# A change to a kernel

A Trainium2 kernel in raw Bass. Each change is traced through the code before it is run; then its result is given, and at the end why.

## The inputs

From the reference program:

~~~python
kernel_name = 'mk_perceiver_d2_seqx_r2_b53e89'
~~~

The reference program's inputs, by name, type and shape:

~~~text
x: float32 [32, 32, 512]
ctx_1024: float32 [32, 257, 512]
L0_attn_w_qkv: float32 [1536, 512]
L0_attn_w_proj: float32 [512, 512]
L0_attn_q_norm_w: float32 [32]
L0_attn_k_norm_w: float32 [32]
L0_ffn_gate_w: float32 [512, 32]
L0_ffn_gate_b: float32 [32]
L0_ffn_w1: float32 [32, 512, 2048]
L0_ffn_b1: float32 [32, 2048]
L0_ffn_w2: float32 [32, 2048, 512]
L0_ffn_b2: float32 [32, 512]
L1_xattn_Wq: float32 [512, 512]
L1_xattn_bq: float32 [512]
L1_xattn_Wk: float32 [512, 512]
L1_xattn_bk: float32 [512]
L1_xattn_Wv: float32 [512, 512]
L1_xattn_bv: float32 [512]
L1_xattn_Wo: float32 [512, 512]
L1_xattn_bo: float32 [512]
L1_attn_norm_g: float32 [512]
L1_attn_norm_b: float32 [512]
L1_attn_qw: float32 [512, 512]
L1_attn_kw: float32 [512, 512]
L1_attn_vw: float32 [512, 512]
L1_attn_ow: float32 [512, 512]
L1_attn_ob: float32 [512]
L1_attn_ffn_norm_g: float32 [512]
L1_attn_ffn_norm_b: float32 [512]
L1_attn_w1: float32 [1024, 512]
L1_attn_b1: float32 [1024]
L1_attn_w2: float32 [512, 1024]
L1_attn_b2: float32 [512]
L1_ffn_w_freq_real: float32 [512, 512]
L1_ffn_w_freq_imag: float32 [512, 512]
L1_ffn_bias: float32 [512]
~~~

## The kernel

This version passes the check below. Parts that the changes do not touch are left out, as marked.

~~~python
import numpy as np
from contextlib import ExitStack
import concourse.bass as bass
from concourse import mybir
B, T, D = 32, 32, 512
S = 257
P = 128
NT = B * T // P
NB = P // T
H, DH = 16, 32
HG, HQ = 4, 4
KD = D // P
# ... lines 13 to 19 left out
F2 = 2 * D
# ... lines 21 to 28 left out
class Steps:
    def __init__(self, eng, sem):
        self.eng, self.sem, self.base, self.per, self.i, self.k = eng, sem, 0, 0, None, 0
    def loop(self, i, per, first):
        self.base += self.k - first * per
        self.i, self.per, self.k = i, per, 0
    def leave(self, end):
        assert self.k == self.per, f"the loop's turn has {self.k} steps, not {self.per}"
        self.base += end * self.per
        self.i, self.k = None, 0
    def step(self, ins):
        ins.then_inc(self.sem, 1)
        self.k += 1
        at = self.base + self.k
        self.eng.wait_ge(self.sem, at if self.i is None else self.i * self.per + at)
def weave(main, side, after):
    left = list(after)
    for n, _ in enumerate(main):
# ... lines 47 to 50 left out
    for _ in side:
        raise AssertionError("a piece is left")
def run(stage):
    for _ in stage:
        pass
def interleave(order, **stages):
    for key in order:
        if key in stages:
            next(stages[key], None)
    for key, stage in stages.items():
        for _ in stage:
            raise AssertionError(f"a piece of {key} is left")
def perceiver_kernel(nc, x, ctx, ctxT, wqkv0T, wproj0T, qkw, qkw_sw, cosT, sinS, gate_w, gate_b,
# ... lines 64 to 67 left out
    with ExitStack() as st:
        def sem(name):
            return st.enter_context(nc.semaphore(name))
        WORDS = 53160
        arena = st.enter_context(nc.sbuf_tensor("arena", [P, WORDS], fp32))
        ps = st.enter_context(nc.psum_tensor("ps", [P, 8, 512], fp32))
# ... lines 74 to 88 left out
            def take(self, *dims):
                n = int(np.prod(dims))
                assert self.at + n <= self.end, (dims, self.at + n - self.end)
                self.at += n
                return view(self.at - n, *dims)
        keep = Region(0, WORDS)
        x_sb = keep.take(NT, D)
        xhat = keep.take(NT, D)
        M_sb = keep.take(KD, D)
        id_sb, tri_sb, ones_sb, gones_sb = (keep.take(P) for _ in range(4))
# ... lines 99 to 104 left out
        half_sb = keep.take(2 * H)
        xn, xnT = keep.take(D), keep.take(KD, P)
        RW = KD * F
        ring_off = [[keep.at + (2 * a + b) * RW for b in range(2)] for a in range(2)]
        w1_sb = [view(ring_off[s][0], KD, F) for s in range(2)]
        w2_sb = [view(ring_off[s][1], FT, D) for s in range(2)]
# ... lines 111 to 113 left out
        C_sb, S_sb, N_sb, Wr_sb, Wi_sb, ATr, ATi = (rM.take(KD, D) for _ in range(7))
        rA = Region(ring_off[1][0], RW)
        wqkv0_sb, wproj0_sb = rA.take(KD, 3 * D), rA.take(KD, D)
        rA = Region(ring_off[1][1], RW)
        ctx_sb = rA.take(NB, SJ, D)
        CW, SW = rA.take(2, DH), rA.take(2, DH)
        cos_sb, sin_sb, qkw_sb, qkws_sb = rA.take(DH), rA.take(DH), rA.take(2, DH), rA.take(2, DH)
        W = Region(work_off, work_size)
        ctxT_sb = W.take(NB, KD, SC * SJ)
        rA = Region(ring_off[0][0], 2 * RW)
# ... lines 124 to 130 stand in the diff
        sA, pA, pT = rA.take(H, T), rA.take(H, T), rA.take(H, T)
        mxA, sumA, rsA = rA.take(H), rA.take(H), rA.take(H)
        PTb = rA.take(H, P)
        oTA = rA.take(KD, P)
        W = Region(work_off, work_size)
        prob, t_a, t_b, oh1, oh2, cnt = (W.take(NT, E) for _ in range(6))
        off_sb = W.take(NT, E)
        pm1, pm2, rv1, rv2, rv3 = (W.take(NT) for _ in range(5))
        kk, pos, val, gidx, sidx = (W.take(2, NT) for _ in range(5))
        W = Region(work_off, work_size)
        hT = [W.take(FT, CAP) for _ in range(2)]
        xeT = [W.take(KD, CAPP) for _ in range(2)]
        y_sb = [W.take(D) for _ in range(2)]
        b2_sb = [W.take(D) for _ in range(2)]
        xe_sb = [W.take(D) for _ in range(2)]
        zeros = view(ring_off[1][0], 4, D)
        yg = view(ring_off[1][1], 2 * NT, D)
        rC = Region(ring_off[0][0], RW)
        WkT_sb, WvT_sb, WqT_sb, WoT_sb = (rC.take(KD, D) for _ in range(4))
        rC = Region(ring_off[0][1], RW)
        wqkv1_sb, ow_sb = rC.take(KD, 3 * D), rC.take(KD, D)
        rC = Region(ring_off[1][0], RW)
        fw1_sb, fw2_sb = rC.take(KD, F2), rC.take(FT2, D)
        W = Region(work_off, work_size)
        ctxT_c = W.take(2, KD, SC * SJ)
        PTd = W.take(H, P)
        bv_sb, bo_sb, ob_sb, fb2_sb, fbias_sb = (W.take(D) for _ in range(5))
        decay_sb = W.take(H, T)
        bq_sb, bk_sb, gng_sb, gnb_sb, fng_sb, fnb_sb = (W.take(KD) for _ in range(6))
        fb1_sb = W.take(FT2)
        gs, gvar = W.take(2 * H), W.take(H)
        gm, g2, grs = (W.take(H) for _ in range(3))
# ... lines 163 to 165 left out
        v_c, P_c, PT_c, kT_c = rC.take(SJ, D), rC.take(HG, S), rC.take(SJ, HG * P), rC.take(KD, S)
        mxc, nmx, smc, rsc = (rC.take(HG) for _ in range(4))
        oTc = rC.take(D)
        rC = Region(NT * D, NT * D)
        r1, t1, x2 = (rC.take(D) for _ in range(3))
        qTs = t1.rearrange("p (k t) -> p k t", k=KD)
        qk1 = rC.take(2, D)
        hT2 = qk1.rearrange("p a (f t) -> p (a f) t", t=P)
        qkT1, v1 = rC.take(2, KD, P), rC.take(D)
        oT1 = v1
        consts_in, x_in, dft_in, wA_in, wC_in, b1_in = (sem(n) for n in (
            "consts_in", "x_in", "dft_in", "wA_in", "wC_in", "b1_in"))
# ... lines 178 to 184 stand in the diff
            "x1_ps", "g_rdy", "hA_rdy", "hTA_ps", "hTA_rdy", "gated_ps"))
        qkv_ps, sq_rdy, vA_rdy, ms_rdy, rs_rdy, qkr_rdy = (sem(n) for n in (
            "qkv_ps", "sq_rdy", "vA_rdy", "ms_rdy", "rs_rdy", "qkr_rdy"))
        qkT_ps, qkT_rdy, s_ps, sA_rdy, pA_rdy, PTb_rdy, oTA_ps, oTA_rdy, proj_ps, gate_ps, lg_rdy, bd_zero = (sem(n) for n in (
            "qkT_ps", "qkT_rdy", "s_ps", "sA_rdy", "pA_rdy", "PTb_rdy", "oTA_ps", "oTA_rdy", "proj_ps", "gate_ps", "lg_rdy", "bd_zero"))
        pr_sub, pr_exp, oh_rdy, cnt_ps, idx_rdy, scattered = (sem(n) for n in (
            "pr_sub", "pr_exp", "oh_rdy", "cnt_ps", "idx_rdy", "scattered"))
        w1_in, w2_in, b2_in, xe_in, y_stored = ([sem(f"{n}{s}") for s in range(2)] for n in (
            "w1_in", "w2_in", "b2_in", "xe_in", "y_stored"))
        xeT_ps, xeT_rdy, h_ps, hb_rdy, hT_rdy, y_ps, y_rdy = (sem(n) for n in (
            "xeT_ps", "xeT_rdy", "h_ps", "hb_rdy", "hT_rdy", "y_ps", "y_rdy"))
        gathered, moe_added = sem("gathered"), sem("moe_added")
        ctxc_in = [sem(f"ctxc_in{s}") for s in range(2)]
        q_ps, Qbd_rdy, k_ps, k_ev, sc_ps, nmx_rdy, exp_c, pn_rdy, v_ps, v_ev, pt_ps, pt_ev, pv_ps, oT_c = (
            sem(n) for n in ("q_ps", "Qbd_rdy", "k_ps", "k_ev", "sc_ps", "nmx_rdy", "exp_c", "pn_rdy",
                             "v_ps", "v_ev", "pt_ps", "pt_ev", "pv_ps", "oT_c"))
        wo_ps, gs_rdy, gst_ps, gv_rdy, grs_rdy = (sem(n) for n in (
            "wo_ps", "gs_rdy", "gst_ps", "gv_rdy", "grs_rdy"))
        qkv1_ps, ssq_rdy, ssc_rdy, nrm_rdy, v1_rdy, q1_rdy, k1_rdy, qkT1_ps, qkT1_rdy, st_ps, PTd_rdy = (
            sem(n) for n in ("qkv1_ps", "ssq_rdy", "ssc_rdy", "nrm_rdy", "v1_rdy", "q1_rdy", "k1_rdy",
                             "qkT1_ps", "qkT1_rdy", "st_ps", "PTd_rdy"))
        oT1_ps, oT1_rdy, ow_ps, f1_ps, f1_rdy, f2_ps, spec_ps, out_rdy, stored = (sem(n) for n in (
            "oT1_ps", "oT1_rdy", "ow_ps", "f1_ps", "f1_rdy", "f2_ps", "spec_ps", "out_rdy", "stored"))
        SCALE = DH ** -0.5
        N_CONST = 8
        WA, WC = 6, 20
# ... lines 211 to 217 stand in the diff
        def bV(j): return (4, 0, 1)[j]
        def bT(j): return (2, 3, 4)[j]
        def bK(m): return m
# ... lines 221 to 223 left out
        def wait(eng, s, value):
            if not (isinstance(value, int) and value <= 0):
                eng.wait_ge(s, value)
# ... lines 227 to 243 stand in the diff
                keys0()
            weave(cross(0, True), head(1), PLAN_C[N_TAIL:])
            with eng.Fori(1, NT - 1) as i:
                if my is not None:
                    my.loop(i, per, 1)
                weave(cross(i, True), chain(tail(i - 1), head(i + 1)), PLAN_C)
            if my is not None:
                my.leave(NT - 1)
            weave(cross(NT - 1, False), tail(NT - 2), PLAN_C[:N_TAIL])
            run(tail(NT - 1))
        block = st.enter_context(nc.Block())
        @block.sync
        def _(sp):
# ... lines 257 to 262 left out
            sp.dma_start(x_sb, x.rearrange("(i p) d -> p i d", p=P)).then_inc(x_in, 16)
# ... lines 264 to 286 left out
            with sp.Fori(1, NT) as i:
# ... lines 288 to 291 left out
            def load_expert(e, s, i):
                def after(sm, value):
                    wait(sp, sm, value)
# ... lines 295 to 298 left out
            def load_rows(e, s):
                wait(sp, xeT_ps, e - 1)
                sp.dma_start(xe_sb[s][0:CAP, :], xe_dram[bass.ts(e, CAP), :]).then_inc(xe_in[s], 16)
                wait(sp, y_rdy, e - 1)
# ... lines 303 to 311 left out
            with sp.Fori(1, E // 2) as i:
# ... lines 313 to 319 left out
            for dst, src in ((WkT_sb, rows(WkT)), (WvT_sb, rows(WvT)), (WqT_sb, rows(WqT)),
                             (bq_sb, bq), (bk_sb, bk), (bv_sb, bv.partition_broadcast(P)),
                             (WoT_sb, rows(WoT)), (bo_sb, bo.partition_broadcast(P)),
                             (wqkv1_sb, rows(wqkv1T)), (gng_sb, gng), (gnb_sb, gnb),
                             (decay_sb, decay), (ow_sb, rows(owT)), (ob_sb, ob.partition_broadcast(P)),
                             (fng_sb, fng), (fnb_sb, fnb), (fb1_sb, fb1),
# ... lines 326 to 341 left out
            def store(i):
                sp.wait_ge(out_rdy, i + 1)
                sp.dma_start(out[bass.ts(i, P), :], x_sb[:, bass.ds(i, 1), :].rearrange("p a d -> p (a d)")
                             ).then_inc(stored, 16)
            tile_c(0, True)
            with sp.Fori(1, NT - 1) as i:
# ... lines 348 to 354 left out
        def _(pool):
# ... lines 356 to 360 left out
                pool.tensor_tensor(dst, src, half_sb[:, 0:src.shape[-1]], ALU.pow).then_inc(done, 1)
            def norm_root(a, n):
                root(veps, rstd, ln_stats[a], n + 1, ln_rstd[a])
# ... lines 364 to 388 stand in the diff
                    pool.indirect_dma_start(
                        out=xe_dram, out_offset=bass.IndirectOffsetOnAxis(ap=uidx[:, 0, k, i:i + 1], axis=0),
                        in_=xhat[:, i, :], in_offset=None, bounds_check=E * CAP - 1, oob_is_err=False
# ... lines 392 to 395 left out
            with pool.Fori(0, E // 2) as i:
# ... lines 397 to 406 left out
            def head(i):
                norm_root(0, NT + i)
                yield
                yield
                yield
            def cross(i, more):
# ... lines 413 to 419 stand in the diff
                yield
                root(ssq, nrm, ssc_rdy, i + 1, nrm_rdy)
                yield
                for _ in range(5):
                    yield
                root(gvar, grs, gv_rdy, 2 * i + 2, grs_rdy)
# ... lines 426 to 432 stand in the diff
            phase_c(pool, head, cross, tail, None, None)
        @block.scalar
        def _(act):
            my = Steps(act, act_step)
            def xT_out(a, n, bank, gain=None, shift=None, dst=xnT):
                act.wait_ge(xT_ps[a], n + 1)
                if gain is None:
                    act.activation(dst, ps[:, bank, :].rearrange("p (k t) -> p k t", k=KD), ACT.Copy
                                   ).then_inc(xT_rdy[a], 1)
                    return
                for k in range(KD):
                    ins = act.activation(dst[:, k, :], ps[:, bank, k * P:(k + 1) * P], ACT.Identity,
                                         bias=shift[:, k:k + 1], scale=gain[:, k:k + 1])
                    if k == KD - 1:
                        ins.then_inc(xT_rdy[a], 1)
                    else:
                        my.step(ins)
# ... lines 450 to 452 left out
            for m in range(KD):
                act.wait_ge(m_ps, m + 1)
                act.activation(M_sb[:, m, :], ps[:, m, :], ACT.Copy, scale=1.0 / D).then_inc(m_sb, 1)
            def gated(i):
                yield
                xT_out(0, i, 0, dst=xnT0)
                yield
                act.wait_ge(x1_ps, i + 1)
                act.activation(g_sb, ps[:, 1, 0:S], ACT.Gelu_apprx_tanh).then_inc(g_rdy, 1)
                yield
                act.wait_ge(hTA_ps, i + 1)
                act.activation(hTA[0:SC, 0:2, :], ps[0:SC, 0, 0:2 * P].rearrange("p (j t) -> p j t", j=2), ACT.Copy
                               ).then_inc(hTA_rdy, 1)
# ... lines 466 to 478 stand in the diff
                yield
                act.wait_ge(qkT_ps, 2 * i + 1)
                act.activation(qT, ps[:, 3, :].rearrange("p (k t) -> p k t", k=KD), ACT.Copy
                               ).then_inc(qkT_rdy, 1)
                act.wait_ge(qkT_ps, 2 * i + 2)
                for q in range(HQ):
                    act.activation(Kbd[q4[q], :, :, q4[q]],
                                   ps[q4[q], 4, :].rearrange("p (g b t) -> p b g t", g=HG, b=NB), ACT.Copy
# ... lines 487 to 493 stand in the diff
                act.wait_ge(oTA_ps, i + 1)
# ... lines 495 to 505 stand in the diff
            def rows_out(e, s):
                act.wait_ge(xeT_ps, e + 1)
                act.activation(xeT[s][:, :, 0:CAP], ps[:, 6 + s, 0:KD * CAP].rearrange("p (k c) -> p k c", k=KD),
# ... lines 509 to 515 left out
            with act.Fori(0, E // 2 - 1) as i:
# ... lines 517 to 522 left out
            def head(i):
                yield
                xT_out(0, NT + i, 5)
# ... lines 526 to 534 left out
            def cross(i, more):
                for b in range(NB):
                    bb = NB * i + b
                    for g in range(HG):
                        act.wait_ge(nmx_rdy, HG * bb + (g + 1))
                        act.activation(P_c[:, g, :], ps[:, bS(g), 0:S], ACT.Exp, bias=nmx[:, g:g + 1],
                                       scale=SCALE, accum_out=smc[:, g:g + 1]).then_inc(exp_c, 1)
# ... lines 542 to 552 left out
                    else:
                        yield
                    yield
                    yield
# ... lines 557 to 563 stand in the diff
                    act.activation(qk1[:, a, :], ps[:, 6 + a, :], ACT.Square, accum_out=ssq[:, a:a + 1]
                                   ).then_inc(ssq_rdy, 1)
                act.activation(v1, ps[:, 5, :], ACT.Copy).then_inc(v1_rdy, 1)
                act.wait_ge(nrm_rdy, i + 1)
# ... lines 568 to 573 left out
                yield
                yield
                act.wait_ge(oT1_ps, i + 1)
                act.activation(oT1, ps[:, 7, :], ACT.Copy).then_inc(oT1_rdy, 1)
# ... lines 578 to 584 stand in the diff
                    ins = act.activation(hT2[:, f, :], ps[:, 5 + f // 4, (f % 4) * P:(f % 4 + 1) * P],
                                         ACT.Silu, bias=fb1_sb[:, f:f + 1], scale=1.0)
                    if f == FT2 - 1:
                        ins.then_inc(f1_rdy, 1)
                    else:
# ... lines 590 to 596 stand in the diff
        @block.vector
        def _(dve):
            my = Steps(dve, dve_step)
            TT, TS, STT = dve.tensor_tensor, dve.tensor_scalar, dve.scalar_tensor_tensor
            def bc(ap, *shape):
                return ap.broadcast_to(list(shape))
            def layer_norm(a, src, dst, n, done=None):
                dve.drain()
                dve.bn_stats(stats, src)
                dve.drain()
                my.step(dve.bn_aggr(mv, stats))
                TS(veps, mv[:, 1:2], LN_EPS, None, ALU.add).then_inc(ln_stats[a], 1)
                dve.wait_ge(ln_rstd[a], n + 1)
                ins = TS(dst, src, mv[:, 0:1], rstd, ALU.subtract, ALU.mult)
                if done is None:
                    my.step(ins)
                else:
                    ins.then_inc(done, 1)
# ... lines 615 to 619 left out
            my.step(TT(CW, qkw_sb, cs, ALU.mult))
            my.step(TT(SW, qkws_sb, sn, ALU.mult))
            dve.wait_ge(m_ps, KD)
            my.step(dve.memset(PTb, 0.0))
            dve.memset(Kbd, 0.0).then_inc(bd_zero, 1)
            dve.wait_ge(consts_in, 16 * N_CONST)
            dve.wait_ge(x_in, 16)
            def tile_of(a, i):
                if isinstance(i, int):
                    return a[:, i, :]
                return a[:, bass.ds(i, 1), :].rearrange("p a d -> p (a d)")
            def gated(i):
                xt = tile_of(x_sb, i)
                layer_norm(0, xt, xn0, i, xn_rdy[0])
                yield
                yield
                dve.wait_ge(g_rdy, i + 1)
                TT(hA, g_sb, ps[:, 1, 0:S], ALU.mult).then_inc(hA_rdy, 1)
# ... lines 638 to 654 stand in the diff
                v4 = "p (a h) d -> p a h d"
                qn4, A4, B4 = (a.rearrange(v4, a=2) for a in (qkn, ropeA, ropeB))
                my.step(TT(A4, qn4, bc(CW.unsqueeze(2), P, 2, H, DH), ALU.mult))
                hd = DH // 2
                my.step(TT(B4[:, :, :, 0:hd], qn4[:, :, :, hd:DH],
                           bc(SW[:, :, 0:hd].unsqueeze(2), P, 2, H, hd), ALU.mult))
                my.step(TT(B4[:, :, :, hd:DH], qn4[:, :, :, 0:hd],
                           bc(SW[:, :, hd:DH].unsqueeze(2), P, 2, H, hd), ALU.mult))
                TT(qkr, ropeA, ropeB, ALU.add).then_inc(qkr_rdy, 1)
# ... lines 664 to 673 stand in the diff
                dve.wait_ge(pA_rdy, i + 1)
                my.step(dve.reduce_sum(sumA, pA, AX.X))
                my.step(dve.reciprocal(rsA, sumA))
                my.step(TT(pA, pA, bc(rsA.unsqueeze(2), P, H, T), ALU.mult))
                my.step(dve.transpose(pT.rearrange("p h t -> p (h t)"), pA.rearrange("p h t -> p (h t)")))
                for b in range(NB):
                    dve.tensor_copy(PTb[q4[b], :, q4[b]], pT[q4[b]]).then_inc(PTb_rdy, 1)
                yield
# ... lines 682 to 695 stand in the diff
                return bc(v.unsqueeze(2), P, NT, E)
            iota3 = bc(iotad_sb.unsqueeze(1), P, NT, E)
            step(dve.reduce_max(rv1, lg, AX.X))
# ... lines 699 to 703 left out
            for k, (oh, pm) in enumerate(((oh1, pm1), (oh2, pm2))):
# ... lines 705 to 709 left out
                if k == 0:
                    step(TS(t_b, oh, -4.0, None, ALU.mult))
                    step(TT(prob, prob, t_b, ALU.add))
            TT(t_a, oh1, oh2, ALU.add).then_inc(oh_rdy, 1)
            step(TT(rv1, pm1, pm2, ALU.add))
# ... lines 715 to 723 left out
            for i in range(1, NT):
                step(TT(off_sb[:, i, :], off_sb[:, i - 1, :], tot[:, i - 1, :], ALU.add))
            step(TT(cnt, off_sb, ps[:, 0, 0:NT * E].rearrange("p (i e) -> p i e", e=E), ALU.add))
# ... lines 727 to 731 left out
            step(TS(kk, kk, -float(CAP), float(E * CAP), ALU.mult, ALU.add))
            step(TS(gidx, pos, float(CAP - 1), None, ALU.min))
            step(TT(gidx, gidx, kk, ALU.add))
            step(TS(val, val, -BIGROW, BIGROW, ALU.mult, ALU.add))
            step(TT(sidx, gidx, val, ALU.add))
# ... lines 737 to 740 left out
            def expert(e, s, i):
                for g in range(NHB):
                    dve.wait_ge(h_ps, NHB * e + (g + 1))
                    fs = slice(g * HB, (g + 1) * HB)
                    TT(hT[s][:, fs, :], ps[:, g, 0:HB * CAPP].rearrange("p (f c) -> p f c", c=CAPP)[:, :, 0:CAP],
                       bc(tile_of(b1_sb, e)[:, fs].unsqueeze(2), P, HB, CAP), ALU.add).then_inc(hb_rdy, 1)
                dve.wait_ge(b2_in[s], 16 * i + 16)
                dve.wait_ge(y_ps, e + 1)
                wait(dve, y_stored[s], 16 * i)
                TT(y_sb[s][0:CAP, :], ps[0:CAP, 4 + s, :], b2_sb[s][0:CAP, :], ALU.add).then_inc(y_rdy, 1)
            for s in range(2):
                expert(s, s, 0)
            with dve.Fori(1, E // 2) as i:
# ... lines 754 to 756 left out
            for i in range(NT):
                for k in range(2):
                    step(STT(x_sb[:, i, :], yg[:, 2 * i + k, :], wts[:, k, i:i + 1], x_sb[:, i, :],
                             ALU.mult, ALU.add))
# ... lines 761 to 763 left out
            def group_sums(src):
                step(TT(t1, src, src, ALU.mult))
                step(dve.reduce_sum(gs[:, 0:H], src.rearrange("p (g c) -> p g c", g=H), AX.X))
                dve.reduce_sum(gs[:, H:2 * H], t1.rearrange("p (g c) -> p g c", g=H), AX.X).then_inc(gs_rdy, 1)
            def group_norm(src, n, bank):
                dve.wait_ge(gst_ps, n + 1)
                step(dve.tensor_copy(gm, ps[:, bank, 0:H]))
                step(TT(g2, gm, gm, ALU.mult))
                step(TT(gvar, ps[:, bank, H:2 * H], g2, ALU.subtract))
                TS(gvar, gvar, 0.0, GN_EPS, ALU.max, ALU.add).then_inc(gv_rdy, 1)
                step(TT(t1.rearrange("p (g c) -> p g c", g=H), src.rearrange("p (g c) -> p g c", g=H),
                        bc(gm.unsqueeze(2), P, H, DH), ALU.subtract))
                dve.wait_ge(grs_rdy, n + 1)
                TT(xn.rearrange("p (g c) -> p g c", g=H), t1.rearrange("p (g c) -> p g c", g=H),
                   bc(grs.unsqueeze(2), P, H, DH), ALU.mult).then_inc(xn_rdy[1], 1)
            def head(i):
                layer_norm(0, tile_of(x_sb, i), xn, NT + i, xn_rdy[0])
# ... lines 781 to 783 left out
                step(TT(qTs, ps[:, 7, :].rearrange("p (k t) -> p k t", k=KD), bc(bq_sb.unsqueeze(2), P, KD, P), ALU.add))
                for q in range(HQ):
                    dve.tensor_copy(Qbd[q4[q], :, :, q4[q]],
                                    qTs[q4[q]].rearrange("p g (b t) -> p b g t", b=NB)).then_inc(Qbd_rdy, 1)
                yield
            def cross(i, more):
                for b in range(NB):
                    bb = NB * i + b
                    for g in range(HG):
                        dve.wait_ge(sc_ps, HG * bb + (g + 1))
                        step(dve.reduce_max(mxc[:, g:g + 1], ps[:, bS(g), 0:S], AX.X))
                        TS(nmx[:, g:g + 1], mxc[:, g:g + 1], -SCALE, None, ALU.mult).then_inc(nmx_rdy, 1)
# ... lines 796 to 800 left out
                    for j in range(SJ):
                        r = SC if j < 2 else SL
                        dve.wait_ge(v_ps, SJ * bb + (j + 1))
                        TT(v_c[0:r, j, :], ps[0:r, bV(j), :], bv_sb[0:r, :], ALU.add).then_inc(v_ev, 1)
# ... lines 805 to 811 left out
                    for q in range(HQ):
                        dve.tensor_copy(o3[q4[q], :, q4[b]], pv[q4[q], :, q4[q]]).then_inc(oT_c, 1)
                    yield
            def decayed(i, a):
# ... lines 816 to 818 left out
                for q in range(NB):
                    STT(PTd[q4[q], h2, q4[q]], sc[q4[q], :, q4[q]], SCALE, decay_sb[q4[q], h2, :],
                        ALU.mult, ALU.mult).then_inc(PTd_rdy, 1)
            def tail(i):
                xt = tile_of(x_sb, i)
# ... lines 824 to 830 stand in the diff
                yield
                yield
                dve.wait_ge(ssq_rdy, 2 * i + 2)
# ... lines 834 to 844 left out
                step(TT(t1, ps[:, 5, :], ob_sb, ALU.add))
                step(TT(x2, r1, t1, ALU.add))
# ... lines 847 to 850 left out
                yield
                yield
                dve.wait_ge(f2_ps, i + 1)
# ... lines 854 to 860 stand in the diff
                step(TT(t1, ps[:, 6, :], fbias_sb, ALU.add))
                TT(xt, xt, t1, ALU.add).then_inc(out_rdy, 1)
                yield
            phase_c(dve, head, cross, tail, my, 43)
        @block.tensor
        def _(pe):
# ... lines 867 to 871 left out
            def chunk(k):
                return slice(k * P, (k + 1) * P)
            def transposes(a, src, n, bank):
                pe.wait_ge(xn_rdy[a], n + 1)
                for k in range(KD):
                    ins = pe.transpose(ps[:, bank, chunk(k)], src[:, chunk(k)], id_sb)
                ins.then_inc(xT_ps[a], 1)
            pe.wait_ge(dft_in, 16 * 5)
            for m in range(KD):
                group(ps[:, m, :], [(a[:, k, chunk(m)], f[:, k, :]) for a, f in ((Wr_sb, C_sb), (Wi_sb, S_sb))
                                    for k in range(KD)], at_ps)
            for m in range(KD):
                group(ps[:, 4 + m, :], [(a[:, k, chunk(m)], f[:, k, :]) for a, f in ((Wr_sb, S_sb), (Wi_sb, N_sb))
                                        for k in range(KD)], at_ps)
            pe.wait_ge(at_sb, 2 * KD)
            for m in range(KD):
                group(ps[:, m, :], [(a[:, k, chunk(m)], f[:, k, :]) for a, f in ((ATr, C_sb), (ATi, S_sb))
# ... lines 889 to 892 left out
            def gated(i):
                yield
                transposes(0, xn0, i, 0)
                yield
                pe.wait_ge(xT_rdy[0], i + 1)
                pe.wait_ge(ctxT_in, 64 * i + 64)
                for k in range(KD):
                    for b in range(NB):
                        ins = pe.matmul(ps[q4[b], 1, 0:S], xnT0[:, k, q4[b]], ctxT_sb[:, b, k, 0:S],
                                        start=(k == 0), stop=(k == KD - 1))
                ins.then_inc(x1_ps, 1)
                yield
                pe.wait_ge(hA_rdy, i + 1)
                for j in range(SJ):
                    r = SC if j < 2 else SL
                    ins = pe.transpose(ps[0:r, 0, chunk(j)], hA[:, j * SC:j * SC + r], id_sb)
                ins.then_inc(hTA_ps, 1)
                yield
                pe.wait_ge(hTA_rdy, 2 * i + 2)
                pe.wait_ge(ctx_in, 128 * i + 128)
                for j in range(SJ):
                    r = SC if j < 2 else SL
                    for b in range(NB):
                        ins = pe.matmul(ps[q4[b], 2, :], hTA[0:r, j, q4[b]], ctx_sb[0:r, b, j, :],
# ... lines 917 to 931 stand in the diff
                rot = qkr.rearrange("p h d -> p (h d)")
                for a in range(2):
                    for k in range(KD):
                        ins = pe.transpose(ps[:, 3 + a, chunk(k)], rot[:, a * D + k * P:a * D + (k + 1) * P], id_sb)
# ... lines 936 to 952 stand in the diff
                        ins = pe.matmul(ps[q4[q], 7, chunk(g)], vA[:, h * DH:(h + 1) * DH], PTb[:, h, :],
                                        start=True, stop=True)
                ins.then_inc(oTA_ps, 1)
                yield
# ... lines 957 to 968 stand in the diff
                pe.matmul(ps[:, n, 0:NT * E], m, ohs, start=True, stop=True).then_inc(cnt_ps, 1)
            def rows_in(e, s, i):
                pe.wait_ge(xe_in[s], 16 * i + 16)
                for k in range(KD):
                    ins = pe.transpose(ps[:, 6 + s, k * CAP:(k + 1) * CAP], xe_sb[s][0:CAP, chunk(k)],
                                       id_sb[0:CAP, 0:CAP])
                ins.then_inc(xeT_ps, 1)
            def hidden(e, s, i):
                pe.wait_ge(xeT_rdy, e + 1)
                pe.wait_ge(w1_in[s], 16 * i + 16)
                for f in range(FT):
                    g, c = f // HB, f % HB
                    group(ps[:, g, c * CAPP:(c + 1) * CAPP],
                          [(w1_sb[s][:, k, chunk(f)], xeT[s][:, k, :]) for k in range(KD)],
                          h_ps if c == HB - 1 else None)
            def result(e, s, i):
                pe.wait_ge(w2_in[s], 16 * i + 16)
                wait(pe, y_rdy, e - 1)
# ... lines 987 to 1002 left out
            with pe.Fori(1, E // 2 - 1) as i:
# ... lines 1004 to 1006 left out
            def head(i):
                yield
                transposes(0, xn, NT + i, 5)
                yield
                pe.wait_ge(xT_rdy[0], NT + i + 1)
                for m in range(KD):
                    group(ps[:, 7, chunk(m)], [(WqT_sb[:, k, chunk(m)], xnT[:, k, :]) for k in range(KD)],
                          q_ps if m == KD - 1 else None)
                yield
            def keys(i, b, before):
                bb = NB * i + b
                pe.wait_ge(ctxc_in[b % 2], 32 * i + 16 * (b // 2 + 1))
                for m in range(KD):
                    if before is not None:
                        pe.wait_ge((v_ev, v_ev, pt_ev, pt_ev)[m], SJ * before + (2, 3, 1, 2)[m])
                    group(ps[:, bK(m), 0:S],
                          [(WkT_sb[:, k, chunk(m)], ctxT_c[:, b % 2, k, 0:S]) for k in range(KD)], k_ps)
                    if m == 1:
                        yield
            def cross(i, more):
                pe.wait_ge(Qbd_rdy, HQ * i + HQ)
                for b in range(NB):
# ... lines 1029 to 1035 left out
                    for j in range(SJ):
                        r = SC if j < 2 else SL
                        if j == 0:
                            wait(pe, oT_c, HQ * bb)
# ... lines 1040 to 1045 left out
                    for j in range(SJ):
# ... lines 1047 to 1049 left out
                        for g in range(HG):
                            ins = pe.transpose(ps[0:r, bT(j), chunk(g)], P_c[:, g, j * SC:j * SC + r], id_sb)
# ... lines 1052 to 1062 left out
                    for g in range(HG):
                        group(ps[:, bPV, chunk(g)],
                              [(v_c[0:r, j, chunk(g)], PT_c[0:r, j, chunk(g)]) for j, r in enumerate((SC, SC, SL))],
                              pv_ps if g == HG - 1 else None)
                    yield
            def group_sums(n, bank):
                pe.wait_ge(gs_rdy, n + 1)
                pe.matmul(ps[:, bank, 0:2 * H], gones_sb, gs, start=True, stop=True).then_inc(gst_ps, 1)
            def tail(i):
                pe.wait_ge(oT_c, NB * HQ * i + NB * HQ)
                group(ps[:, 6, :], [(oTc[:, chunk(k)], WoT_sb[:, k, :]) for k in range(KD)], wo_ps)
# ... lines 1074 to 1082 stand in the diff
                          qkv1_ps if a == 2 else None)
                yield
                pe.wait_ge(q1_rdy, i + 1)
                pe.wait_ge(k1_rdy, i + 1)
                for a in range(2):
                    for k in range(KD):
                        ins = pe.transpose(ps[:, 6 + a, chunk(k)], qk1[:, a, chunk(k)], id_sb)
# ... lines 1090 to 1092 left out
                for a in range(2):
                    if a:
                        pe.wait_ge(PTd_rdy, 2 * NB * i + NB)
                    for g in range(HG):
                        for q in range(2 * a, 2 * a + 2):
                            ins = pe.matmul(ps[:, 5 + q % 2, chunk(g)], qkT1[q4[q], 1, g, :], qkT1[q4[q], 0, g, :],
# ... lines 1099 to 1102 left out
                for g in range(HG):
                    for q in range(HQ):
                        h = HQ * g + q
                        ins = pe.matmul(ps[q4[q], 7, chunk(g)], v1[:, h * DH:(h + 1) * DH], PTd[:, q * HG + g, :],
                                        start=True, stop=True)
                ins.then_inc(oT1_ps, 1)
                yield
                pe.wait_ge(oT1_rdy, i + 1)
                group(ps[:, 5, :], [(oT1[:, chunk(k)], ow_sb[:, k, :]) for k in range(KD)], ow_ps)
# ... lines 1112 to 1120 stand in the diff
                          f1_ps if f == FT2 - 1 else None)
                yield
# ... lines 1123 to 1131 stand in the diff
def constants():
    c = {}
    n = np.arange(D)
    ang = 2.0 * np.pi * ((n[:, None] * n[None, :]) % D) / D
# ... lines 1136 to 1142 left out
    c["gones"] = ((p[:, None] // T == p[None, :] // T) / float(T * D // H)).astype(np.float32)
# ... lines 1144 to 1151 left out
    gam = (1.0 - np.exp(np.linspace(np.log(1.0 / 32.0), np.log(1.0 / 512.0), H))).astype(np.float32)
    dec = np.zeros((T, H, T), np.float32)
# ... lines 1154 to 1161 left out
def kernel(**inputs):
# ... lines 1163 to 1168 left out
    laid = {
        "x": a["x"].reshape(B * T, D),
# ... lines 1171 to 1193 left out
    aps["out"] = nc.dram_tensor("out_0", (B * T, D), fp32, kind="ExternalOutput").ap()
    aps["xe_dram"] = nc.dram_tensor("xe_rows", (E * CAP, D), fp32).ap()
    aps["y_dram"] = nc.dram_tensor("y_rows", (E * CAP, D), fp32).ap()
    perceiver_kernel(nc, **aps)
    r = _run(nc, [arrays], core_ids=[0])
    return np.asarray(r.results[0]["out_0"]).reshape(B, T, D)
~~~

## The check

Each version is built for the chip and then run in the instruction-level simulator with its race detector on. The run must end, and the outputs must be finite and agree with the reference within bounds. A version can fail by a data race, a semaphore race, a deadlock, NaN or inf, wrong values, a read of memory that it has not written, or a refusal by the build. The simulator fills memory that was never written with NaN and refuses most reads of bytes that still belong to an earlier tile.

## Change 1, to the kernel above

~~~diff
--- before.py
+++ after.py
@@ -124,7 +124,7 @@
         g_sb, hA, hTA = rA.take(S), rA.take(S), rA.take(SJ, P)
         qkn, ropeA, ropeB, qkr, sq = (rA.take(2 * H, DH) for _ in range(5))
         ms, rs = rA.take(2 * H), rA.take(2 * H)
-        xn0, xnT0 = rA.take(D), rA.take(KD, P)
+        xn0, xnT0, xn1 = rA.take(D), rA.take(KD, P), rA.take(D)
         qT = rA.take(HG, P)
         Kbd = rA.take(NB, HG, P)
         vA = rA.take(D)
@@ -178,7 +178,7 @@
         pads_zero, zeros_set, xe_zeroed, half_set = (sem(n) for n in ("pads_zero", "zeros_set", "xe_zeroed", "half_set"))
         dve_step, act_step = sem("dve_step"), sem("act_step")
         at_ps, at_sb, m_ps, m_sb = sem("at_ps"), sem("at_sb"), sem("m_ps"), sem("m_sb")
-        ln_stats, ln_rstd, xn_rdy, xT_ps, xT_rdy = ([sem(f"{n}{a}") for a in range(2)] for n in (
+        ln_stats, ln_rstd, xn_rdy, xT_ps, xT_rdy = ([sem(f"{n}{a}") for a in range(3)] for n in (
             "ln_stats", "ln_rstd", "xn_rdy", "xT_ps", "xT_rdy"))
         ctxT_in, ctx_in = sem("ctxT_in"), sem("ctx_in")
         x1_ps, g_rdy, hA_rdy, hTA_ps, hTA_rdy, gated_ps = (sem(n) for n in (
@@ -211,7 +211,7 @@
         q4 = [slice(32 * q, 32 * q + 32) for q in range(4)]
         HB = 4
         NHB = FT // HB
-        PLAN_A = "aagazgzazggzgzaa"
+        PLAN_A = "agzawwgagzgagzaa"
         PLAN_C = [0, 2, 4, 5, 8, 10, 11, 13, 15, 17, 19, 20, 21, 23, 25, 26, 27, 29]
         N_TAIL = 15
         def bS(g): return g
@@ -227,17 +227,19 @@
         def chain(*stages):
             for stage in stages:
                 yield from stage
-        def phase_a(eng, gated, first, second, my, per):
+        def phase_a(eng, gated, scored, attended, routed, my, per):
             run(gated(0))
-            interleave(PLAN_A, a=first(0, 0), g=gated(1))
-            with eng.Fori(1, NT - 1) as i:
+            interleave(PLAN_A, a=scored(0), g=gated(1))
+            interleave(PLAN_A, a=scored(1), g=gated(2), z=attended(0))
+            with eng.Fori(2, NT - 1) as i:
                 if my is not None:
-                    my.loop(i, per, 1)
-                interleave(PLAN_A, a=first(i, 2 * i - 1), z=second(i - 1, 2 * i), g=gated(i + 1))
+                    my.loop(i, per, 2)
+                interleave(PLAN_A, a=scored(i), g=gated(i + 1), z=attended(i - 1), w=routed(i - 2))
             if my is not None:
                 my.leave(NT - 1)
-            interleave(PLAN_A, a=first(NT - 1, 2 * NT - 3), z=second(NT - 2, 2 * NT - 2))
-            run(second(NT - 1, 2 * NT - 1))
+            interleave(PLAN_A, a=scored(NT - 1), z=attended(NT - 2), w=routed(NT - 3))
+            interleave(PLAN_A, z=attended(NT - 1), w=routed(NT - 2))
+            run(routed(NT - 1))
         def phase_c(eng, head, cross, tail, my, per, keys0=None):
             run(head(0))
             if keys0 is not None:
@@ -364,25 +366,28 @@
             def gated(i):
                 norm_root(0, i)
                 yield
-                for _ in range(4):
-                    yield
-            def first(i, n):
-                norm_root(1, n)
-                yield
+                yield
+                yield
+                yield
+                norm_root(1, i)
+                yield
+            def scored(i):
                 yield
                 yield
                 root(ms, rs, ms_rdy, i + 1, rs_rdy)
                 yield
                 yield
                 yield
-            def second(i, n):
-                yield
-                yield
-                norm_root(1, n)
-                yield
-                yield
-                yield
-            phase_a(pool, gated, first, second, None, None)
+                yield
+            def attended(i):
+                yield
+                yield
+                norm_root(2, i)
+                yield
+            def routed(i):
+                yield
+                yield
+            phase_a(pool, gated, scored, attended, routed, None, None)
             pool.wait_ge(idx_rdy, 2)
             for i in range(NT):
                 for k in range(2):
@@ -413,7 +418,7 @@
                 for _ in range(8 * NB):
                     yield
             def tail(i):
-                norm_root(1, 2 * i + 2 * NT)
+                norm_root(1, 2 * i + NT)
                 yield
                 root(gvar, grs, gv_rdy, 2 * i + 1, grs_rdy)
                 yield
@@ -426,7 +431,7 @@
                 yield
                 yield
                 yield
-                norm_root(1, 2 * i + (2 * NT + 1))
+                norm_root(1, 2 * i + (NT + 1))
                 yield
                 yield
                 yield
@@ -466,13 +471,13 @@
                 act.activation(hTA[0:SL, 2, :], ps[0:SL, 0, 2 * P:3 * P], ACT.Copy).then_inc(hTA_rdy, 1)
                 yield
                 yield
-            def first(i, n):
-                yield
-                xT_out(1, n, 3)
+            def scored(i):
+                xT_out(1, i, 3)
                 yield
                 act.wait_ge(qkv_ps, i + 1)
                 act.activation(sq, ps[:, 4:6, :].rearrange("p a (h d) -> p (a h) d", h=H), ACT.Square
                                ).then_inc(sq_rdy, 1)
+                yield
                 yield
                 wait(act, oTA_ps, i)
                 act.activation(vA, ps[:, 6, :], ACT.Copy).then_inc(vA_rdy, 1)
@@ -487,7 +492,7 @@
                                    ).then_inc(qkT_rdy, 1)
                 yield
                 yield
-            def second(i, n):
+            def attended(i):
                 act.wait_ge(sA_rdy, i + 1)
                 act.activation(pA, sA, ACT.Exp).then_inc(pA_rdy, 1)
                 yield
@@ -495,11 +500,12 @@
                 act.activation(oTA, ps[:, 7, :].rearrange("p (k t) -> p k t", k=KD), ACT.Copy).then_inc(oTA_rdy, 1)
                 yield
                 yield
-                xT_out(1, n, 7)
+            def routed(i):
+                xT_out(2, i, 7)
                 yield
                 yield
             act.wait_ge(bd_zero, 1)
-            phase_a(act, gated, first, second, None, None)
+            phase_a(act, gated, scored, attended, routed, None, None)
             act.wait_ge(pr_sub, 1)
             act.activation(prob, t_a, ACT.Exp).then_inc(pr_exp, 1)
             act.wait_ge(pads_zero, 1)
@@ -557,7 +563,7 @@
             def tail(i):
                 yield
                 yield
-                xT_out(1, 3 * i + 2 * NT, 5, gng_sb, gnb_sb)
+                xT_out(1, 3 * i + NT, 5, gng_sb, gnb_sb)
                 yield
                 act.wait_ge(qkv1_ps, i + 1)
                 for a in range(2):
@@ -578,7 +584,7 @@
                 yield
                 yield
                 yield
-                xT_out(1, 3 * i + (2 * NT + 1), 7, fng_sb, fnb_sb)
+                xT_out(1, 3 * i + (NT + 1), 7, fng_sb, fnb_sb)
                 yield
                 act.wait_ge(f1_ps, i + 1)
                 for f in range(FT2):
@@ -590,7 +596,7 @@
                         my.step(ins)
                 yield
                 yield
-                xT_out(1, 3 * i + (2 * NT + 2), 5)
+                xT_out(1, 3 * i + (NT + 2), 5)
                 yield
                 yield
             phase_c(act, head, cross, tail, my, 13, lambda: run(keys_out(0)))
@@ -638,17 +644,16 @@
                 yield
                 yield
                 dve.wait_ge(gated_ps, i + 1)
-                my.step(TT(xt, xt, ps[:, 2, :], ALU.add))
-                yield
-            def first(i, n):
-                xt = tile_of(x_sb, i)
-                layer_norm(1, xt, xn, n, xn_rdy[1])
-                yield
+                TT(xt, xt, ps[:, 2, :], ALU.add)
+                layer_norm(1, xt, xn1, i, xn_rdy[1])
+                yield
+            def scored(i):
                 yield
                 yield
                 dve.wait_ge(sq_rdy, i + 1)
                 my.step(dve.reduce_sum(ms, sq, AX.X))
                 TS(ms, ms, 1.0 / DH, RMS_EPS, ALU.mult, ALU.add).then_inc(ms_rdy, 1)
+                yield
                 dve.wait_ge(rs_rdy, i + 1)
                 my.step(TT(qkn, ps[:, 4:6, :].rearrange("p a (h d) -> p (a h) d", h=H),
                            bc(rs.unsqueeze(2), P, 2 * H, DH), ALU.mult))
@@ -664,10 +669,10 @@
                 yield
                 yield
                 yield
-            def second(i, n):
+            def attended(i):
                 xt = tile_of(x_sb, i)
                 dve.wait_ge(s_ps, i + 1)
-                my.step(STT(sA, ps[:, 7, :].rearrange("p (h t) -> p h t", h=H), SCALE,
+                my.step(STT(sA, ps[:, 6, :].rearrange("p (h t) -> p h t", h=H), SCALE,
                             bc(causal_sb.unsqueeze(1), P, H, T), ALU.mult, ALU.add))
                 my.step(dve.reduce_max(mxA, sA, AX.X))
                 TT(sA, sA, bc(mxA.unsqueeze(2), P, H, T), ALU.subtract).then_inc(sA_rdy, 1)
@@ -682,14 +687,15 @@
                 yield
                 dve.wait_ge(proj_ps, i + 1)
                 TT(xt, xt, ps[:, 7, :], ALU.add)
-                layer_norm(1, xt, xn, n, xn_rdy[1])
+                layer_norm(2, xt, xn, i, xn_rdy[2])
                 my.step(TS(tile_of(xhat, i), xt, mv[:, 0:1], rstd, ALU.subtract, ALU.mult))
                 yield
+            def routed(i):
                 yield
                 dve.wait_ge(gate_ps, i + 1)
                 TT(tile_of(lg, i), ps[:, 7, 0:E], gb_sb, ALU.add).then_inc(lg_rdy, 1)
                 yield
-            phase_a(dve, gated, first, second, my, 16)
+            phase_a(dve, gated, scored, attended, routed, my, 15)
             dve.wait_ge(lg_rdy, NT)
             step = my.step
             def over_e(v):
@@ -824,7 +830,7 @@
                 dve.wait_ge(wo_ps, i + 1)
                 step(TT(t1, ps[:, 6, :], bo_sb, ALU.add))
                 TT(xt, xt, t1, ALU.add)
-                layer_norm(1, xt, r1, 2 * i + 2 * NT)
+                layer_norm(1, xt, r1, 2 * i + NT)
                 group_sums(r1)
                 yield
                 group_norm(r1, 2 * i, 7)
@@ -854,7 +860,7 @@
                 step(TT(t1, ps[:, 7, :], fb2_sb, ALU.add))
                 step(TT(t1, t1, x2, ALU.add))
                 TT(xt, xt, t1, ALU.add)
-                layer_norm(1, xt, xn, 2 * i + (2 * NT + 1), xn_rdy[1])
+                layer_norm(1, xt, xn, 2 * i + (NT + 1), xn_rdy[1])
                 yield
                 yield
                 dve.wait_ge(spec_ps, i + 1)
@@ -917,15 +923,16 @@
                                         start=(j == 0), stop=(j == SJ - 1))
                 ins.then_inc(gated_ps, 1)
                 yield
-            def first(i, n):
-                yield
-                transposes(1, xn, n, 3)
-                yield
-                pe.wait_ge(xT_rdy[1], n + 1)
-                wait(pe, vA_rdy, i)
+            def scored(i):
+                transposes(1, xn1, i, 3)
+                yield
+                pe.wait_ge(xT_rdy[1], i + 1)
                 for a in range(3):
+                    if a == 2:
+                        wait(pe, sA_rdy, i)
                     group(ps[:, 4 + a, :], [(xnT[:, k, :], wqkv0_sb[:, k, a * D:(a + 1) * D]) for k in range(KD)],
                           qkv_ps if a == 2 else None)
+                yield
                 yield
                 yield
                 pe.wait_ge(qkr_rdy, i + 1)
@@ -936,17 +943,18 @@
                     ins.then_inc(qkT_ps, 1)
                 yield
                 pe.wait_ge(qkT_rdy, 5 * i + 5)
-                wait(pe, lg_rdy, i)
+                pe.wait_ge(vA_rdy, i + 1)
                 for g in range(HG):
                     for b in range(NB):
-                        ins = pe.matmul(ps[q4[b], 7, chunk(g)], qT[:, g, q4[b]], Kbd[:, b, g, :],
+                        ins = pe.matmul(ps[q4[b], 6, chunk(g)], qT[:, g, q4[b]], Kbd[:, b, g, :],
                                         start=True, stop=True)
                 ins.then_inc(s_ps, 1)
                 yield
-            def second(i, n):
+            def attended(i):
                 yield
                 pe.wait_ge(PTb_rdy, NB * i + NB)
                 pe.wait_ge(vA_rdy, i + 1)
+                wait(pe, lg_rdy, i - 1)
                 for g in range(HG):
                     for q in range(HQ):
                         h = HQ * g + q
@@ -957,12 +965,13 @@
                 pe.wait_ge(oTA_rdy, i + 1)
                 group(ps[:, 7, :], [(oTA[:, k, :], wproj0_sb[:, k, :]) for k in range(KD)], proj_ps)
                 yield
-                transposes(1, xn, n, 7)
-                yield
-                pe.wait_ge(xT_rdy[1], n + 1)
+            def routed(i):
+                transposes(2, xn, i, 7)
+                yield
+                pe.wait_ge(xT_rdy[2], i + 1)
                 group(ps[:, 7, 0:E], [(xnT[:, k, :], gw_sb[:, k, :]) for k in range(KD)], gate_ps)
                 yield
-            phase_a(pe, gated, first, second, None, None)
+            phase_a(pe, gated, scored, attended, routed, None, None)
             pe.wait_ge(oh_rdy, 1)
             ohs = t_a.rearrange("p i e -> p (i e)")
             for n, m in enumerate((tri_sb, ones_sb)):
@@ -1074,9 +1083,9 @@
                 yield
                 group_sums(2 * i, 7)
                 yield
-                transposes(1, xn, 3 * i + 2 * NT, 5)
-                yield
-                pe.wait_ge(xT_rdy[1], 3 * i + (2 * NT + 1))
+                transposes(1, xn, 3 * i + NT, 5)
+                yield
+                pe.wait_ge(xT_rdy[1], 3 * i + (NT + 1))
                 for a in range(3):
                     group(ps[:, (6, 7, 5)[a], :],
                           [(xnT[:, k, :], wqkv1_sb[:, k, a * D:(a + 1) * D]) for k in range(KD)],
@@ -1112,9 +1121,9 @@
                 yield
                 group_sums(2 * i + 1, 6)
                 yield
-                transposes(1, xn, 3 * i + (2 * NT + 1), 7)
-                yield
-                pe.wait_ge(xT_rdy[1], 3 * i + (2 * NT + 2))
+                transposes(1, xn, 3 * i + (NT + 1), 7)
+                yield
+                pe.wait_ge(xT_rdy[1], 3 * i + (NT + 2))
                 for f in range(FT2):
                     group(ps[:, 5 + f // 4, chunk(f % 4)],
                           [(fw1_sb[:, k, chunk(f)], xnT[:, k, :]) for k in range(KD)],
@@ -1123,9 +1132,9 @@
                 pe.wait_ge(f1_rdy, i + 1)
                 group(ps[:, 7, :], [(hT2[:, f, :], fw2_sb[:, f, :]) for f in range(FT2)], f2_ps)
                 yield
-                transposes(1, xn, 3 * i + (2 * NT + 2), 5)
-                yield
-                pe.wait_ge(xT_rdy[1], 3 * i + (2 * NT + 3))
+                transposes(1, xn, 3 * i + (NT + 2), 5)
+                yield
+                pe.wait_ge(xT_rdy[1], 3 * i + (NT + 3))
                 group(ps[:, 6, :], [(xnT[:, k, :], M_sb[:, k, :]) for k in range(KD)], spec_ps)
                 yield
             phase_c(pe, head, cross, tail, None, None, lambda: run(keys(0, 0, None)))
~~~

### Trace

1. The diff in order.
   - Arena: `xn1` (512 words) joins the `ring_off[0]` region.
   - Semaphores: five families go from 2 to 3 members.
   - `PLAN_A` is a new string, and `phase_a` runs four stages over turns 2..NT-2.
   - Pool: norm roots move to `gated` (index 1) and `attended` (index 2).
   - Scalar: `scored`, `attended` and `routed`, with `xT_out(2, i, 7)`.
   - Vector: `gated` ends with `layer_norm(1, …, xn1)`, scores are read from bank 6, and the step count goes from 16 to 15.
   - Tensor: scores go to bank 6, an `sA_rdy` wait is new, and the `lg_rdy` wait moves and becomes `i - 1`.
   - Phase C: the offset `2 * NT` becomes `NT`.

2. Space for `xn1`.
   - RW holds `wqkv0_sb` plus `wproj0_sb`, 6144 + 2048 = 8192 words, so 2·RW is at least 16384.
   - The region's listed takes are 898 + 5120 + 64 + 1536 + 512 + 2048 + 512 + 1536 + 48 + 2048 + 512 = 14834 words.
   - It fits with 1550 words to spare.

3. Do the pieces fit the plan? The letters of `agzawwgagzgagzaa` are a×6, g×5, z×3, w×2. Yields counted on all five-stage users:
   - `gated` has 5, `scored` 6, `attended` 3 and `routed` 2, on each of Pool, Scalar, Vector and Tensor.
   - No assertion fires. Pieces run as a1 g1 z1 a2 w1 w2 g2 a3 g3 z2 g4 a4 g5 z3 a5 a6.

4. Vector step count. The residual add in `gated` loses its `my.step`; each layer norm with `done` still has one step (`bn_aggr`), so 16 becomes 15. `my.loop(i, per, 2)` matches a loop from 2. The unstepped add is followed by `dve.drain()` at the top of `layer_norm`.

5. Are `mv`, `veps` and `rstd` shared safely among three norms? On Vector they run at g1, g5 and z3, and on Pool the roots sit at g1, g5 and z3, with the `ms` root at a3. Each Pool root waits for its own `ln_stats[a]`, raised after Vector's previous use. This closes.

6. Buffers `xn1`, `xnT` and `xn`.
   - `xn1` for tile i+1 is written at g5 after `gated_ps`, which Tensor raises after a1's transposes of tile i have been issued and completed in order; the Trainium skill's TensorE page states that matmuls start and complete in program order.
   - `xnT` is overwritten at w1 only after `xT_ps[2]`, which follows the QKV matmuls on the same queue.
   - `xn` is rewritten at z3 after `proj_ps(i-1)`, later than w1. All close.

7. Bank 6. Scores(i) wait `vA_rdy, i + 1`, so the V copy has read the bank. QKV part 2 of tile i waits `sA_rdy, i`, so Vector has read scores(i-1). That `sA_rdy` comes from z1, which needs only `s_ps` of the prior turn, so there is no cycle. Banks 3, 4 and 5: Tensor has met `qkr_rdy` and `qkT_rdy, 5 * i + 5` before the next tile writes. `vA` is rewritten after `oTA_ps, i`. These close.

8. Bank 7, now shared by attended (PV, projection) and routed (transpose, gate). In turn i=2, Tensor issues:
   - w1: `transposes(2, xn, i, 7)` for tile 0, after `xn_rdy[2]`, which follows Vector's read of projection(0).
   - w2: gate of tile 0 into `ps[:, 7, 0:E]`, raising `gate_ps` to 1.
   - g2 and g3: banks 0 and 1 for tile 3.
   - z2: PV of tile 1 into `ps[q4[q], 7, chunk(g)]`, covering all 512 columns.
   
   Vector reads the gate result in `TT(tile_of(lg, i), ps[:, 7, 0:E], gb_sb, ALU.add).then_inc(lg_rdy, 1)`. After tile 0, `lg_rdy` is 1.

9. Does Tensor's PV of tile 1 wait for that read? Its new wait is `wait(pe, lg_rdy, i - 1)` with stage index 1, so it asks for at least 0 and holds nothing back. A middle turn with general tile j: routed(j-1) is in the same turn and leaves `lg_rdy` at j, but attended(j) waits only for j-1, the value left by routed(j-2) a turn earlier. In the last interleave, attended(NT-1) waits for NT-2 = 6 while routed(NT-2) brings the count to 7. The wait lags by one every time.

10. Could another wait order the two?
    - `PTb_rdy, NB * i + NB`: those copies are at z1 on Vector, ahead of w2, so they say nothing of the read at w2.
    - `vA_rdy, i + 1` for tile j was raised by Scalar one turn earlier.
    - Between w2 and z2 Tensor waits on `xn_rdy[0]` (Vector's g1, before w2) and on `xT_rdy[0]` (Scalar's g2).
    - Scalar before its g2 waits on `xT_ps[1]`, `sA_rdy` (Vector z1), `qkv_ps`, `xT_ps[2]` and `xT_ps[0]`; none follows Vector's w2.
    - `ctxT_in` comes from a DMA for tile i+1's context, whose issue lines are left out; the printed waits tie it to nothing at w2.
    - Tensor's first wait on Vector work after w2 is `hA_rdy` at g4, after z2.
    
    So PV(j) may write bank 7 while Vector still reads gate(j-1).

11. What does an overlap mean? The PSUM page of the Trainium skill says that a TensorE write and a VectorE read of one bank and quadrant at the same time raise an error, and the bytes overlap too, since columns 0..E-1 belong to chunk 0. In the old code the scores' `wait(pe, lg_rdy, i)` covered the routed result of tile i-1 before bank 7 was rewritten; the moved wait no longer does.

12. Phase C offsets: transposes, normalisations and roots of index 1 now total NT in phase A, one per tile, and the consumers use `3 * i + NT` for xT and `2 * i + NT` for the norms. Index 2 is unused in C. The counts agree.

13. Weighing: space, plan, step counts, bank 6 and the phase C offsets hold. The bank 7 rewrite is unordered against Vector's gate read in every turn from 2 on, whatever the timing. The forecast is a data race on PSUM bank 7, reported when PV of tile 1 meets the gate read of tile 0.

Verdict before the run: it fails with a data race (chance of passing: 7 in 100).

### Result

The version failed with a data race.

~~~text
PsumBankConflict: PSUM bank conflict (core 0): PE WRITE(ps) and the earlier DVE READ(ps) both use PSUM bank 7, partitions 0-31, and nothing orders them: the earlier instruction is DVE instruction #85 and engine PE is only synchronized with DVE instructions through #84.
Prior Instruction I-1528 : DVE TensorTensor out=[dt.float32@arena_set:R[DVE_tmp_1537][[53160, 128], [1, 32]]] in=[dt.float32@ps_set+3584:[[4096, 128], [1, 32]], dt.float32@arena_set+10944:[[53160, 128], [1, 32]]] op=AluOpType.add  update:S[lg_rdy]++1
Current Instruction I-3281 :  PE Matmult wait:S[lg_rdy]>=R[PE_tmp_3278] out=[dt.float32@ps_set+3584:[[4096, 32], [1, 128]]] in=[dt.float32@arena_set+25100:[[53160, 128], [1, 128]], dt.float32@arena_set+23004:[[53160, 128], [1, 32]]] start_tensor_calc=True stop_tensor_calc=True tile_size=(128, 32) tile_position=(0, 0) 
~~~

## Trying a fix

Steps 8 to 10 found it. DVE instruction #85, gate read I-1528, starts at `ps_set+3584`, bank 7; PE's I-3281 is the PV matmul, synchronized only through #84. `wait(pe, lg_rdy, i - 1)` must ask for `i`, which includes `routed(i - 1)`.

~~~diff
--- before.py
+++ after.py
@@ -955,5 +955,5 @@
                 pe.wait_ge(PTb_rdy, NB * i + NB)
                 pe.wait_ge(vA_rdy, i + 1)
-                wait(pe, lg_rdy, i - 1)
+                wait(pe, lg_rdy, i)
                 for g in range(HG):
                     for q in range(HQ):
~~~

The first PV matmul of tile i now follows the gate read of tile i-1. No cycle arises: w2 precedes z2 in the plan, and Vector's w2 needs only `gate_ps` from Tensor's w2. For tile 0 the wait is skipped, and in the last interleave `routed(NT-2)` supplies NT-1. The sibling waits `sA_rdy, i` and `oTA_ps, i` count correctly. The remaining risk is a hidden fault, perhaps in left-out DMA waits at the end of phase A. Chance of passing: 91 in 100.

The patched version passed the check.

The passing run confirms that `wait(pe, lg_rdy, i)` orders the PV writes behind the gate read and that no hidden fault follows in the simulator; the patched version was not run on a chip. The patch cures the fault and keeps the four-stage pipeline. It gives up only an overlap of `attended(i)`'s PV with Vector's read for tile i-1, which was the race itself. No second place to mend shows. The forecast's worry about left-out DMA waits was a guess, and the check found no fault there.

## Why change 1 failed

The deciding rule is in the Trainium skill's PSUM page: accesses by two engines to one bank and quadrant must be kept apart. The next writer of bank 7 therefore has to be ordered after the last read.

In the passing kernel `wait(pe, lg_rdy, i)` before the scores protected the bank.

A chip could be harmed: by that page, overlapping accesses raise `PSUM_COLLISION` and readers mostly get wrong data. Not run.

The trace in hindsight. The forecast was right. Step 9 decided it, and step 10 searched the other waits. Recounted, the 14834 words, the piece counts, NT = 8 and the last-turn values 6 and 7 hold. Step 3 errs in "all five-stage users": `phase_a` takes four stages. The result settles the doubt in step 10 about `ctxT_in`, whose issue lines are left out: it did not order the pair. The message does not print the tile, so step 13's "PV of tile 1 meets the gate read of tile 0" stays likely. The patched version passed with the one index changed, which agrees with the counts that steps 3 to 7 and 12 found sound.

To carry over. When a software-pipelining change moves a stage and rebases its wait index, recount for one turn what the semaphore holds after the last access to the shared PSUM bank and quadrant, and check that the next access from another engine is ordered after it, by a wait for at least that count or by another chain of waits.
